# A change to a kernel

A Trainium2 kernel in raw Bass. Each change is traced through the code before it is run; then its result is given, and at the end why.

## The inputs

The reference program's inputs, by name, type and shape:

~~~text
x: float32 [128, 128, 256]
ctx_1024: float32 [128, 128, 256]
L0_xattn_ln1_g: float32 [256]
L0_xattn_ln1_b: float32 [256]
L0_xattn_ln2_g: float32 [256]
L0_xattn_ln2_b: float32 [256]
L0_xattn_ln3_g: float32 [256]
L0_xattn_ln3_b: float32 [256]
L0_xattn_a1_wq: float32 [256, 256]
L0_xattn_a1_wk: float32 [256, 256]
L0_xattn_a1_wv: float32 [256, 256]
L0_xattn_a1_wo: float32 [256, 256]
L0_xattn_a1_bo: float32 [256]
L0_xattn_a2_wq: float32 [256, 256]
L0_xattn_a2_wk: float32 [256, 256]
L0_xattn_a2_wv: float32 [256, 256]
L0_xattn_a2_wo: float32 [256, 256]
L0_xattn_a2_bo: float32 [256]
L0_xattn_ff_w1: float32 [256, 2048]
L0_xattn_ff_b1: float32 [2048]
L0_xattn_ff_w2: float32 [1024, 256]
L0_xattn_ff_b2: float32 [256]
L0_xattn_d_q1: float32 [1]
L0_xattn_d_k1: float32 [1]
L0_xattn_d_v1: float32 [1]
L0_xattn_d_w1: float32 [1]
L0_xattn_d_q2: float32 [1]
L0_xattn_d_k2: float32 [1]
L0_xattn_d_v2: float32 [1]
L0_xattn_d_w2: float32 [1]
~~~

## The kernel

This version passes the check below. Parts that the changes do not touch are left out, as marked.

~~~python
from contextlib import ExitStack
import concourse.bass as bass
from concourse import mybir
F32, F32R, BF16, F16 = mybir.dt.float32, mybir.dt.float32r, mybir.dt.bfloat16, mybir.dt.float16
I8, U8, U16, I32 = mybir.dt.int8, mybir.dt.uint8, mybir.dt.uint16, mybir.dt.int32
ALU = mybir.AluOpType
ACT = mybir.ActivationFunctionType
AX = mybir.AxisListType
P = 128
NB, D, H = 128, 256, 16
DH = D // H
C = D // P
GS = 4
TOK = GS * P
NG = NB // GS
FF = 4 * D
FB = FF // P
EPS = 1e-5
SCALE = DH ** -0.5
STEPS = 16
LOOP = 10
ACT_SUMS = (2, 2, 2, 1, 1, 1, 0, 1, 0, 1, 0, 1, 0, 1, 2, 2)
JOBS = [
    [("ctxT", 0), ("ctxT", 1), ("down", 2), ("wo2", 2)],
    [("k2", 0), ("down", 3)],
    [("k2", 1), ("v2", 0), ("wo2", 3)],
    [("v2", 1)],
    [("ln2T", 0), ("ln2T", 1), ("wo1", 0)],
    [("ln3T", 0), ("ln3T", 1), ("q2", 0), ("q2", 1)],
    [("gate", 0), ("gate", 1)],
    [("wo1", 1), ("up", 0), ("up", 1), ("ln1T", 0), ("ln1T", 1)],
    [("q1", 0), ("gate", 2), ("gate", 3)],
    [("wo1", 2), ("up", 2), ("up", 3)],
    [("q1", 1), ("gate", 4), ("gate", 5)],
    [("wo1", 3), ("up", 4), ("up", 5)],
    [("k1", 0), ("gate", 6), ("gate", 7)],
    [("up", 6), ("up", 7), ("k1", 1)],
    [("v1", 0), ("down", 0), ("wo2", 0)],
    [("v1", 1), ("down", 1), ("wo2", 1)],
]
FIRST_FULL = 3
NL = 3
SLOT = {job: n for n, job in enumerate(job for step in JOBS for job in step)}
def group_of(kind, arg):
    if kind in ("ln1T", "q1", "k1", "v1"):
        return 1
    if kind == "wo1":
        return 0
    if kind in ("ctxT", "k2", "v2", "ln2T", "q2"):
        return -1
    if kind == "wo2":
        return -1 if arg < 2 else -2
    if kind == "down":
        return -2 if arg < 2 else -3
    return -2
class Iteration:
    def __init__(self, i, like):
        self.i, self.like = i, like
        self.jobs = {}
        for step in JOBS:
            for kind, arg in step:
                if 0 <= like + group_of(kind, arg) < NG:
                    self.jobs[kind, arg] = len(self.jobs)
    def has(self, offset):
        return 0 <= self.like + offset < NG
    def step_jobs(self, t):
        return [j for j in JOBS[t] if j in self.jobs]
    def jobs_before(self):
        first = min(self.like, FIRST_FULL)
        before = sum(len(Iteration(k, k).jobs) for k in range(-1, first))
        if self.like <= FIRST_FULL:
            return before
        full = len(Iteration(FIRST_FULL, FIRST_FULL).jobs)
        if self.like < NG - 1:
            return (self.i - FIRST_FULL) * full + before
        return (NG - 1 - FIRST_FULL) * full + before + sum(len(Iteration(k, k).jobs) for k in range(NG - 1, self.like))
    def job(self, kind, arg):
        return self.jobs_before() + self.jobs[kind, arg]
    def bank(self, kind, arg):
        return SLOT[kind, arg] % NL
    def uses(self, b):
        return sum(self.bank(*j) == b for j in self.jobs)
    def turn_of(self, kind, arg):
        return sum(self.bank(*j) == self.bank(kind, arg) for j in self.jobs if self.jobs[j] < self.jobs[kind, arg])
    def has_duo(self, t):
        return self.has(0) if t < STEPS // 2 else self.has(-1)
    def duo(self, t):
        if self.like == 0:
            return t
        if self.like == NG:
            return STEPS * (NG - 1) + t
        return self.i * STEPS + (t - STEPS // 2)
    def earlier(self):
        return Iteration(self.i - 1, self.like - 1)
    def ahead(self, t):
        return (self, t) if t < STEPS else (Iteration(self.i + 1, self.like + 1), t - STEPS)
    def back(self, t):
        return (self, t) if t >= 0 else (self.earlier(), t + STEPS)
def build(nc, a, out):
    ctx = ExitStack()
    with ctx:
        def sb(name, shape, dt):
            return ctx.enter_context(nc.sbuf_tensor(name, shape, dt))
        def sem(name):
            return ctx.enter_context(nc.semaphore(name))
        def split(name, shape):
            return sb(name + "_hi", shape, F32R), sb(name + "_lo", shape, F32R)
        W = {k: split(k, [P, C, D]) for k in ("q1", "k1", "v1", "q2", "k2", "v2")}
        W["w1"] = split("w1", [P, C, 2 * FF])
        WO = {k: sb(k, [P, C, D], F32) for k in ("wo1", "wo2")}
# ... lines 111 to 119 left out
        v1_bias = sb("v1_bias", [P, D], F32)
        qk_bias = sb("qk_bias", [P, 3, C], F32)
        ff_bias = sb("ff_bias", [P, 2 * FB], F32)
        half_parity = sb("half_parity", [P, 2], F32)
        ident_f = sb("ident_f", [P, P], F32)
        minus_half = sb("minus_half", [P, GS], F32)
        xin = sb("xin", [P, GS, D], F32)
        xr = sb("xr", [P, GS, D], F32)
        xa = sb("xa", [P, GS, D], F32)
        xb2 = sb("xb2", [P, GS, D], F32)
        x2 = sb("x2", [P, GS, D], F32)
        xb3 = sb("xb3", [P, GS, D], F32)
        bn = sb("bn", [P, 3, GS, 6], F32)
        mv = sb("mv", [P, 3, GS, 2], F32)
        var_eps = sb("var_eps", [P, 3, GS], F32)
        rstd = sb("rstd", [P, 3, GS], F32)
        neg_mean = sb("neg_mean", [P, 3, GS], F32)
        offset = sb("offset", [P, 3, GS], F32)
        hq_hi, hq_lo = split("hq", [P, C, TOK])
        hf_hi, hf_lo = split("hf", [P, C, TOK])
        q8 = sb("q8", [P, 2, 2, TOK], I8)
        v8 = sb("v8", [P, 2, D], I8)
        qb = [sb(f"qb{s}", [P, C, TOK], BF16) for s in (1, 2)]
        km = [sb(f"km{s}", [P, C, 2, TOK], BF16) for s in (1, 2)]
        vp = [sb(f"vp{s}", [P, GS, 2, H // 2, 32], BF16) for s in (1, 2)]
        o = sb("o", [P, 2, C, P], F32)
        gelu = sb("gelu", [P, 4, TOK], F32)
# ... lines 147 to 154 left out
        S = ctx.enter_context(nc.psum_tensor("S", [P, 4, 512], F32))
        O = ctx.enter_context(nc.psum_tensor("O", [P, 512], F32))
        L = [ctx.enter_context(nc.psum_tensor(f"L{b}", [P, 512], F32)) for b in range(NL)]
        par_in = sem("par_in"); w_in = sem("w_in"); const_done = sem("const_done"); const_pool = sem("const_pool")
        par_done = sem("par_done"); w_raw_used = sem("w_raw_used"); w_step = sem("w_step")
        x_in = sem("x_in"); ctx_in = sem("ctx_in"); xr_in = sem("xr_in"); out_done = sem("out_done")
        job_done = sem("job_done")
        emptied = [sem(f"emptied{b}") for b in range(NL)]
# ... lines 163 to 165 left out
        pt_in = [sem(f"pt_in{r}") for r in range(2)]; o_done = sem("o_done")
        hi_done = {k: sem(f"{k}_hi") for k in ("ctxT", "ln1T", "ln2T", "ln3T")}
        bn_done = [sem(f"bn_done{s}") for s in (1, 2, 3)]
        mv_done = [sem(f"mv_done{s}") for s in (1, 2, 3)]
# ... lines 170 to 173 left out
        v_cast = [sem(f"v_cast{s}") for s in (1, 2)]
        xb1_done = sem("xb1_done"); xb2_done = sem("xb2_done")
        xb3_done = sem("xb3_done")
        w2_in = sem("w2_in")
        pool_waited = sem("pool_waited"); dve_waited = sem("dve_waited"); sp_waited = sem("sp_waited")
        x_v = a["x"].rearrange("(g b) s d -> g s b d", b=GS)
        ctx_v = a["ctx_1024"].rearrange("(g b) s d -> g s b d", b=GS)
        out_v = out.rearrange("(g b) s d -> g s b d", b=GS)
        def of_group(view, g):
            if isinstance(g, int):
                return view[g]
            return view[bass.ds(g, 1)].rearrange("o s b d -> (o s) b d")
        def wait(eng, s, value):
            if not isinstance(value, int) or value > 0:
                eng.wait_ge(s, value)
        def run(eng, body):
            for i in range(-1, FIRST_FULL):
                body(Iteration(i, i))
            with eng.Fori(FIRST_FULL, NG - 1) as i:
                body(Iteration(i, LOOP))
            for i in range(NG - 1, NG + 3):
                body(Iteration(i, i))
        def used_before(it, b):
            first = min(it.like, FIRST_FULL)
            before = sum(Iteration(k, k).uses(b) for k in range(-1, first))
            if it.like <= FIRST_FULL:
                return before
            full = Iteration(FIRST_FULL, FIRST_FULL).uses(b)
            if it.like < NG - 1:
                return (it.i - FIRST_FULL) * full + before
            return (NG - 1 - FIRST_FULL) * full + before + sum(Iteration(k, k).uses(b) for k in range(NG - 1, it.like))
        def wait_emptied(eng, it, kind, arg):
            b = it.bank(kind, arg)
            eng.wait_ge(emptied[b], used_before(it, b) + it.turn_of(kind, arg) + 1)
        def wait_bank(eng, it, kind, arg):
            b = it.bank(kind, arg)
            wait(eng, emptied[b], used_before(it, b) + it.turn_of(kind, arg))
        def wait_all_before(eng, it):
            for b in range(NL):
                wait(eng, emptied[b], used_before(it, b))
        def wait_x2(eng, it):
            wait_emptied(eng, it, "wo2", 3)
            if it.bank("wo2", 2) != it.bank("wo2", 3):
                wait_emptied(eng, it, "wo2", 2)
        def unit(it, t):
            if it.like == 0:
                return t // 2
            if it.like == NG:
                return (STEPS * (NG - 1) + t) // 2
            return it.i * (STEPS // 2) + (t - STEPS // 2) // 2
        def wo_unit(it, kind, s):
            if kind == "wo1":
                return it, 2 * s
            return (it, 8 + 2 * s) if s < 2 else (it.earlier(), 8 + 2 * s)
        def cast_order(kind, arg):
            return {"q1": 0, "k1": 2, "k2": 0, "q2": 2}[kind] + arg
        block = ctx.enter_context(nc.Block())
        stage = ex[:, :, :].rearrange("p r n -> p (r n)")
        w_dram = {
            "q1": "a1_wq", "k1": "a1_wk", "v1": "a1_wv", "wo1": "a1_wo",
            "q2": "a2_wq", "k2": "a2_wk", "v2": "a2_wv", "wo2": "a2_wo",
        }
        PIECES = [["q1", "k1", "v1", "wo1"], ["q2", "k2", "v2", "wo2"], ["w1", 0], ["w1", 1]]
        @block.sync
        def _(sp):
            sp.sem_inc(out_done, 16)
            with nc.allow_non_contiguous_dma(reason="small parameters, once"):
                for s in range(3):
                    sp.dma_start(ln_g[:, s, :], a[f"ln{s + 1}_g"].rearrange("(c p) -> p c", p=P)).then_inc(par_in, 16)
                    sp.dma_start(ln_b[:, s, :], a[f"ln{s + 1}_b"].rearrange("(c p) -> p c", p=P)).then_inc(par_in, 16)
                for n, k in enumerate(("q1", "k1", "v1", "w1", "q2", "k2", "v2", "w2")):
                    sp.dma_start(delta[:, n:n + 1], a[f"d_{k}"].rearrange("(o n) -> o n", o=1).to_broadcast([P, 1])).then_inc(par_in, 16)
                for n, k in enumerate(("a1_bo", "a2_bo", "ff_b2")):
                    sp.dma_start(bias_row[:, n, :], a[k].rearrange("(o n) -> o n", o=1).to_broadcast([P, D])).then_inc(par_in, 16)
                sp.dma_start(ff_bias[:, :], a["ff_b1"].rearrange("(m p) -> p m", p=P)).then_inc(par_in, 16)
            for n, piece in enumerate(PIECES):
                wait(sp, w_step, n)
                if piece[0] == "w1":
                    sp.dma_start(stage, a["ff_w1"][piece[1] * P:(piece[1] + 1) * P, :]).then_inc(w_in, 64)
                else:
                    for j, k in enumerate(piece):
                        sp.dma_start(stage[:, j * C * D:(j + 1) * C * D].rearrange("p (c n) -> p c n", c=C),
                                     a[w_dram[k]].rearrange("(c p) n -> p c n", p=P)).then_inc(w_in, 16)
            sp.dma_start(W2[:, :, :], a["ff_w2"].rearrange("(f p) n -> p f n", p=P)).then_inc(w2_in, 16)
            def store(it, g, s):
                wait_emptied(sp, it, "down", 2 * s)
                sp.sem_inc(sp_waited, 1)
                wait_emptied(sp, it, "down", 2 * s + 1)
                sp.sem_inc(sp_waited, 1)
                sp.dma_start(of_group(out_v, g)[:, 2 * s:2 * s + 2, :], xb3[:, 2 * s:2 * s + 2, :]).then_inc(out_done, 16)
            def turn(it, t):
                n, r = it.duo(t), t % 2
                sp.wait_ge(norm_done, n + 1)
                sp.sem_inc(sp_waited, 1)
                wait(sp, pv_done, n - 1)
                sp.sem_inc(sp_waited, 1)
                sp.dma_start_transpose(pt[:, r, :, :], pn[:, r, :].bitcast(F16)).then_inc(pt_in[r], 16)
            def body(it):
                i = it.i
                for t in range(STEPS):
                    b, bt = it.back(t - 2)
                    if b.has_duo(bt):
                        turn(b, bt)
                    if t == 1 and it.earlier().has(-2):
                        store(it.earlier(), i - 3, 0)
                    if t == 1 and it.has(1):
                        wait(sp, job_done, it.job("ctxT", 1) + 1 if it.has(-1) else it.jobs_before())
                        sp.sem_inc(sp_waited, 1)
                        sp.dma_start(xin[:, :, :], of_group(x_v, i + 1)).then_inc(x_in, 16)
                    if t == 3 and it.has(-3):
                        store(it, i - 3, 1)
                    if t == 8 and it.has(0):
                        wait(sp, job_done, it.job("ln1T", 1) + 1 if it.has(1) else it.job("ctxT", 1) + 1)
                        sp.sem_inc(sp_waited, 1)
                        sp.dma_start(xin[:, :, :], of_group(ctx_v, i)).then_inc(ctx_in, 16)
                    if t == 13 and it.has(1):
                        if it.has(0):
                            wait_emptied(sp, it, "wo1", 3)
                            sp.sem_inc(sp_waited, 1)
                            wait_emptied(sp, it, "wo1", 2)
                        sp.sem_inc(sp_waited, 1)
                        sp.dma_start(xr[:, :, :], of_group(x_v, i + 1)).then_inc(xr_in, 16)
            run(sp, body)
            sp.wait_ge(out_done, NG * 2 * 16 + 16)
        @block.tensor
        def _(pe):
            bias_wide = gelu[:, 0, 0:C * P].rearrange("p (c n) -> p c n", c=C)
            pe.wait_ge(par_done, 1)
            for n, piece in enumerate(PIECES):
                pe.wait_ge(w_in, 64 * (n + 1))
                if piece[0] == "q1":
                    for j in range(2):
                        for m in range(C):
# ... lines 307 to 310 left out
                    for c in range(C):
                        last = pe.matmul(L[1][:, 0:D], bias_wide[:, c, :], stage[:, (2 * C + c) * D:(2 * C + c + 1) * D],
                                         start=c == 0, stop=c == C - 1)
                elif piece[0] == "q2":
                    for m in range(C):
                        for c in range(C):
# ... lines 317 to 326 left out
            def transposes(it, kind, c, src):
                for s in range(GS):
                    last = pe.transpose(L[it.bank(kind, c)][:, s * P:(s + 1) * P], src[:, s, c * P:(c + 1) * P], ident_f[:, :])
                last.then_inc(job_done, 1)
            def three_passes(dst, w, h, blocks, start_free=True):
                n = 0
                for c in range(blocks):
                    for x, y in ((0, 0), (0, 1), (1, 0)):
                        last = pe.matmul(dst, w(x, c), h(y, c), start=n == 0, stop=n == 3 * blocks - 1)
                        n += 1
                return last
            def feature_job(it, kind, arg, w, m, h):
                three_passes(L[it.bank(kind, arg)][:, :], lambda x, c: W[w][x][:, c, m * P:(m + 1) * P],
                             lambda y, c: h[y][:, c, :], C).then_inc(job_done, 1)
            def token_job(it, kind, arg, w, h, blocks):
                for s in range(2):
                    tok = slice((2 * arg + s) * P, (2 * arg + s + 1) * P)
                    last = three_passes(L[it.bank(kind, arg)][:, s * D:(s + 1) * D], lambda x, c: h[x][:, c, tok],
                                        lambda y, c: W[w][y][:, c, :], blocks)
                last.then_inc(job_done, 1)
            def whole_job(it, kind, arg, h, w, blocks):
                dst = L[it.bank(kind, arg)][:, 0:D]
                for c in range(blocks):
                    last = pe.matmul(dst, h(c), w(c), start=c == 0, stop=c == blocks - 1)
                last.then_inc(job_done, 1)
            hq, hf = (hq_hi, hq_lo), (hf_hi, hf_lo)
            def wait_transposed(it, kind, arg, source):
                for c in range(C):
                    if it.bank(source, c) != it.bank(kind, arg):
                        wait_emptied(pe, it, source, c)
            def job(it, kind, arg):
                i = it.i
                wait_bank(pe, it, kind, arg)
                if kind == "ctxT":
                    pe.wait_ge(ctx_in, (i - 1) * 16 + 16)
                    transposes(it, kind, arg, xin)
                elif kind == "ln1T":
                    pe.wait_ge(norm_x[0], i + 2)
                    transposes(it, kind, arg, xin)
                elif kind == "ln2T":
                    pe.wait_ge(norm_x[1], i)
                    transposes(it, kind, arg, xa)
                elif kind == "ln3T":
                    pe.wait_ge(norm_x[2], i - 1)
                    transposes(it, kind, arg, x2)
                elif kind in ("q1", "k1", "q2", "k2"):
                    wait_transposed(it, kind, arg, {"q1": "ln1T", "k1": "ln1T", "q2": "ln2T", "k2": "ctxT"}[kind])
                    feature_job(it, kind, arg, kind, arg, hq)
                elif kind in ("v1", "v2"):
                    wait_transposed(it, kind, arg, {"v1": "ln1T", "v2": "ctxT"}[kind])
                    token_job(it, kind, arg, kind, hq, C)
                elif kind in ("gate", "up"):
                    wait_transposed(it, kind, arg, "ln3T")
                    feature_job(it, kind, arg, "w1", arg + (FB if kind == "gate" else 0), hf)
                elif kind == "down":
                    if arg < 2:
                        wait_emptied(pe, it, "up", FB - 2)
                        wait_emptied(pe, it, "up", FB - 1)
                    tok = slice(arg * P, (arg + 1) * P)
                    whole_job(it, kind, arg, lambda c: y[:, c, tok], lambda c: W2[:, c, :], FB)
                else:
                    src, step = wo_unit(it, kind, arg)
                    pe.wait_ge(o_done, unit(src, step) + 1)
                    r = (step // 2) % 2
                    whole_job(it, kind, arg, lambda c: o[:, r, c, :], lambda c: WO[kind][:, c, :], C)
            def scores(it, t):
                n, att, s, hf_ = it.duo(t), t // 8, t // 2 % GS, t % 2
                wait(pe, exp_done, (n - 1) * 2)
                pe.wait_ge(qk_cast[att], (it.i - att + 1) * 4)
                for q in range(2):
                    p = 2 * hf_ + q
                    rows = slice(32 * p, 32 * p + 32)
                    for c in range(C):
                        last = pe.matmul(S[:, p, c * 256:(c + 1) * 256].rearrange("p (h k) -> p h k", h=2),
                                         qb[att][rows, c, s * P:(s + 1) * P], km[att][rows, c, :, s * P:(s + 1) * P],
                                         start=True, stop=True)
                last.then_inc(scores_done, 1)
            def pv(it, t):
                n, att, s, hf_, r = it.duo(t), t // 8, t // 2 % GS, t % 2, t % 2
                if hf_ == 0:
                    wait(pe, o_done, unit(it, t))
# ... lines 408 to 417 left out
            def body(it):
                for t in range(STEPS):
                    f, ft = it.ahead(t + 1)
                    if t % 2 == 0 and f.has_duo(ft):
                        scores(f, ft)
                    b, bt = it.back(t - 2)
                    jobs = it.step_jobs(t)
                    head = 0 if t % 2 == 0 and jobs and jobs[0][0][:2] == "wo" else 1
                    for j in jobs[:head]:
                        job(it, *j)
                    tail = 3 if jobs and jobs[0][0].endswith("T") else 2
                    for j in jobs[head:tail]:
                        job(it, *j)
                    f, ft = it.ahead(t + 2)
                    if t % 2 == 0 and f.has_duo(ft):
                        scores(f, ft)
                    for j in jobs[tail:]:
                        job(it, *j)
                    if b.has_duo(bt):
                        pv(b, bt)
            run(pe, body)
        @block.scalar
        def _(act):
            scale_reg = [act.alloc_register(f"score_scale{s}") for s in (1, 2)]
            act.wait_ge(par_done, 1)
            for s in range(2):
                act.reg_load(scale_reg[s], score_scale[0:1, s:s + 1].bitcast(I32))
            def exps(it, t, q):
                n, r, att = it.duo(t), t % 2, t // 8
                if q == 0:
                    act.wait_ge(shift_done, n + 1)
                    wait(act, norm_done, n - 1)
                for h in range(4 * q, 4 * q + 4):
                    kw = {"accum_out": total[:, r, h:h + 1]} if q >= 2 - ACT_SUMS[t] else {}
                    last = act.activation(ex[:, r, h * P:(h + 1) * P], S[:, 2 * r + q, (h % 4) * P:(h % 4 + 1) * P],
                                          ACT.Exp, bias=shift[:, r, h:h + 1], scale=scale_reg[att], **kw)
                last.then_inc(exp_done, 1)
            def o_out(it, t):
                act.wait_ge(pv_done, it.duo(t) + 1)
                act.activation(o[:, t // 2 % 2, :, :].rearrange("p c n -> p (c n)"), O[:, 0:C * P],
                               ACT.Copy, scale=2.0 ** 24).then_inc(o_done, 1)
            def job(it, kind, arg):
                i, bank = it.i, it.bank(kind, arg)
                if kind in ("ctxT", "ln1T", "ln2T", "ln3T"):
                    act.wait_ge(job_done, it.job(kind, arg) + 1)
                    dst = hf_hi if kind == "ln3T" else hq_hi
                    act.activation(dst[:, arg, :], L[bank][:, :], ACT.Copy).then_inc(hi_done[kind], 1)
                elif kind in ("q1", "k1", "q2", "k2"):
                    st = int(kind[1]) - 1
                    g = i + group_of(kind, arg)
                    k = cast_order(kind, arg)
                    act.wait_ge(job_done, it.job(kind, arg) + 1)
                    wait(act, qk_cast[st], g * 4 + k - 1)
                    col = {"q1": 0, "k1": 1, "q2": 2}.get(kind)
                    bias = 0.0 if col is None else qk_bias[:, col, arg:arg + 1]
                    act.activation(q8[:, st, k % 2, :], L[bank][:, :], ACT.Identity, bias=bias).then_inc(emptied[bank], 1)
                elif kind == "gate":
                    act.wait_ge(job_done, it.job(kind, arg) + 1)
                    act.activation(gelu[:, arg % 4, :], L[bank][:, :], ACT.Gelu,
                                   bias=ff_bias[:, FB + arg:FB + arg + 1]).then_inc(emptied[bank], 1)
            def ln_norm(st, x, g):
                act.wait_ge(rstd_done[st], g + 1)
                for s in range(GS):
                    last = act.activation(x[:, s, :], x[:, s, :], ACT.Identity, scale=rstd[:, st, s:s + 1],
                                          bias=offset[:, st, s:s + 1])
                last.then_inc(norm_x[st], 1)
            def layer_norms(it, t):
                i = it.i
                if t == 3 and it.has(-1):
                    act.wait_ge(xb2_done, i)
                    ln_norm(1, xa, i - 1)
                if t == 2 and it.has(1):
                    ln_norm(0, xin, i + 1)
                if t == 4 and it.has(-2):
                    act.wait_ge(xb3_done, i - 1)
                    ln_norm(2, x2, i - 2)
            def body(it):
                for t in range(STEPS):
                    jobs = it.step_jobs(t)
                    early = 2 if jobs and jobs[0][0].endswith("T") else 0
                    for q in range(2):
                        if it.has_duo(t):
                            exps(it, t, q)
                        if q == 0:
                            for j in jobs[:early]:
                                job(it, *j)
                    b, bt = it.back(t - 3)
                    if bt % 2 and b.has_duo(bt):
                        o_out(b, bt)
                    for j in jobs[early:]:
                        job(it, *j)
                    layer_norms(it, t)
            run(act, body)
        @block.vector
        def _(dve):
            done = [0]
            def chain(ins):
                ins.then_inc(const_done, 1)
                done[0] += 1
                dve.wait_ge(const_done, done[0])
# ... lines 518 to 538 left out
            dve.memset(pn[:, :, :], 0).then_inc(par_done, 1)
            def split_weight(name, src, sel, scale):
                hi, lo = W[name]
                for c, col in scale:
                    last = dve.tensor_scalar(src[:, c], src[:, c], col, None, ALU.mult)
                if scale:
                    chain(last)
                chain(dve.tensor_copy(sel(hi), src))
                return dve.tensor_tensor(sel(lo), src, sel(hi).bitcast(F32), ALU.subtract)
            used = 0
            for n, piece in enumerate(PIECES):
# ... lines 550 to 561 left out
                if piece[0] == "w1":
                    c = piece[1]
                    last = split_weight("w1", stage.rearrange("p (c n) -> p c n", c=1), lambda x: x[:, c:c + 1, :],
                                 [(0, ln_g[:, 2, c:c + 1])])
                else:
                    for j, k in enumerate(piece):
                        src = stage[:, j * C * D:(j + 1) * C * D].rearrange("p (c n) -> p c n", c=C)
# ... lines 569 to 576 left out
            def heads(ap):
                return ap.rearrange("p (h k) -> p h k", k=P)
            def row_max(it, t):
                n, r = it.duo(t), t % 2
                dve.wait_ge(scores_done, n + 1)
                wait(dve, exp_done, (n - 1) * 2)
                dve.tensor_reduce(negmax[:, r, :], heads(S[:, 2 * r:2 * r + 2, :].rearrange("p a n -> p (a n)")), AX.X, ALU.max,
                                  negate=True).then_inc(max_done, 1)
            def max_shift(it, t):
                n, r = it.duo(t), t % 2
                dve.wait_ge(max_done, n + 1)
                dve.tensor_scalar(shift[:, r, :], negmax[:, r, :], score_scale[:, t // 8:t // 8 + 1], None,
                                  ALU.mult).then_inc(shift_done, 1)
            def total_count(it, t):
                made = [k for k in range(STEPS) if ACT_SUMS[k] < 2]
                done = len([k for k in made if k <= t])
                half = len([k for k in made if k < STEPS // 2])
                if it.like == 0:
                    return done
                return it.i * len(made) - (len(made) - half) + done - (half if it.like == NG else 0)
            def row_sum(it, t):
                n, r = it.duo(t), t % 2
                dve.wait_ge(exp_done, (n + 1) * 2)
                m = 8 - 4 * ACT_SUMS[t]
                if m:
                    dve.tensor_reduce(total[:, r, 0:m], heads(ex[:, r, 0:m * P]), AX.X, ALU.add).then_inc(total_done, 1)
            def sum_inverse(it, t):
                n, r = it.duo(t), t % 2
                if ACT_SUMS[t] < 2:
                    dve.wait_ge(total_done, total_count(it, t))
                wait(dve, norm_done, n - 1)
                dve.reciprocal(inv_total[:, r, :], total[:, r, :]).then_inc(inv_done, 1)
            def cast(it, kind, arg):
                st = int(kind[1]) - 1
                k = cast_order(kind, arg)
                wait_emptied(dve, it, kind, arg)
                last_scores(it, st)
                src = q8[:, st, k % 2, :]
                if kind[0] == "q":
                    dve.tensor_copy(qb[st][:, arg, :], src).then_inc(qk_cast[st], 1)
                else:
                    dve.tensor_scalar(km[st][:, arg, 0, :], src, half_parity[:, 0:1], None, ALU.mult)
                    dve.tensor_scalar(km[st][:, arg, 1, :], src, half_parity[:, 1:2], None,
                                      ALU.mult).then_inc(qk_cast[st], 1)
            def job(it, kind, arg):
                i, bank = it.i, it.bank(kind, arg)
                g = i + group_of(kind, arg)
                if kind in ("ctxT", "ln1T", "ln2T", "ln3T"):
                    dve.wait_ge(job_done, it.job(kind, arg) + 1)
                    dve.wait_ge(hi_done[kind], g * C + arg + 1)
                    hi, lo = (hf_hi, hf_lo) if kind == "ln3T" else (hq_hi, hq_lo)
                    dve.tensor_tensor(lo[:, arg, :], L[bank][:, :], hi[:, arg, :].bitcast(F32),
                                      ALU.subtract).then_inc(emptied[bank], 1)
                elif kind in ("v1", "v2"):
                    st = int(kind[1]) - 1
                    dve.wait_ge(job_done, it.job(kind, arg) + 1)
                    wait(dve, v_cast[0], v_casts(it, st, arg, 0))
                    wait(dve, v_cast[1], v_casts(it, st, arg, 1))
                    src = L[bank][:, :].rearrange("p (s n) -> p s n", s=2)
                    if st == 0:
                        dve.tensor_tensor(v8[:, :, :], src, v1_bias[:, :].unsqueeze(1).to_broadcast([P, 2, D]),
                                          ALU.add).then_inc(emptied[bank], 1)
                    else:
                        dve.tensor_copy(v8[:, :, :], src).then_inc(emptied[bank], 1)
                    wait_emptied(dve, it, kind, arg)
                    last_products(it, st)
                    for par in range(2):
                        v_in = v8[:, :, :].rearrange("p s (a h d) -> p s a h d", h=2, d=DH)[:, :, :, par, :]
                        v_out = vp[st][:, 2 * arg:2 * arg + 2, par, :, par * DH:(par + 1) * DH]
                        last = dve.tensor_copy(v_out, v_in)
                    last.then_inc(v_cast[st], 1)
                elif kind == "wo1":
                    dve.wait_ge(job_done, it.job(kind, arg) + 1)
                    dve.wait_ge(xb1_done, g + 1)
                    dve.tensor_tensor(xa[:, arg, :], L[bank][:, 0:D], xr[:, arg, :], ALU.add).then_inc(emptied[bank], 1)
                elif kind == "wo2":
                    dve.wait_ge(job_done, it.job(kind, arg) + 1)
                    dve.wait_ge(xb2_done, g + 1)
                    dve.tensor_tensor(x2[:, arg, :], L[bank][:, 0:D], xb2[:, arg, :], ALU.add).then_inc(emptied[bank], 1)
                elif kind == "up":
                    dve.wait_ge(job_done, it.job(kind, arg) + 1)
                    wait_emptied(dve, it, "gate", arg)
                    dve.scalar_tensor_tensor(out=y[:, arg, :], in0=L[bank][:, :], scalar=ff_bias[:, arg:arg + 1],
                                             in1=gelu[:, arg % 4, :], op0=ALU.add, op1=ALU.mult).then_inc(emptied[bank], 1)
                elif kind == "down":
                    dve.wait_ge(job_done, it.job(kind, arg) + 1)
                    dve.wait_ge(xb3_done, g + 1)
                    dve.tensor_tensor(xb3[:, arg, :], L[bank][:, 0:D], xb3[:, arg, :], ALU.add).then_inc(emptied[bank], 1)
            def v_casts(it, st, arg, other):
                if other == st:
                    return (it.i + (1 if st == 0 else -1)) * 2 + arg
                if st == 0:
                    return it.i * 2 if it.has(-1) else 0
                return (it.i + 1) * 2 if it.has(0) else NG * 2
            def last_scores(it, st):
                if st == 0 and it.has(0):
                    dve.wait_ge(scores_done, it.duo(7) + 1)
                if st == 1 and it.earlier().has(-1):
                    dve.wait_ge(scores_done, it.earlier().duo(15) + 1)
            def last_products(it, st):
                if st == 0 and it.has(0):
                    dve.wait_ge(pv_done, it.duo(7) + 1)
                if st == 1 and it.earlier().has(-1):
                    dve.wait_ge(pv_done, it.earlier().duo(15) + 1)
            def ln_stats(it, st, x, g):
                for s in range(GS):
                    last = dve.bn_stats(bn[:, st, s, :], x[:, s, :])
                last.then_inc(bn_done[st], 1)
                dve.wait_ge(bn_done[st], g + 1)
                dve.sem_inc(dve_waited, 1)
                for s in range(GS):
                    last = dve.bn_aggr(mv[:, st, s, :], bn[:, st, s, :])
                last.then_inc(mv_done[st], 1)
            def late(it, t, kind, arg):
                jobs = it.step_jobs(t)
                n = len(jobs)
                while n > 0 and jobs[n - 1][0] in ("wo1", "wo2", "down") and jobs[n - 1] != ("wo2", 3):
                    n -= 1
                return (kind, arg) in jobs[n:]
            def layer_norms(it, t):
                i = it.i
                if t == 0 and it.has(-1):
                    wait_all_before(dve, it)
                    ln_stats(it, 1, xa, i - 1)
                if t == 2 and it.has(-2):
                    wait_x2(dve, it)
                    ln_stats(it, 2, x2, i - 2)
                if t == 1 and it.has(1):
                    dve.wait_ge(x_in, (i + 2) * 16)
                    ln_stats(it, 0, xin, i + 1)
            def body(it):
                for t in range(STEPS):
                    b1, t1 = it.back(t - 1)
                    if b1.has_duo(t1):
                        row_sum(b1, t1)
                    for j in b1.step_jobs(t1):
                        if late(b1, t1, *j):
                            job(b1, *j)
                    if b1.has_duo(t1):
                        sum_inverse(b1, t1)
                    f, ft = it.ahead(t + 1)
                    if f.has_duo(ft):
                        row_max(f, ft)
                    jobs = [j for j in it.step_jobs(t) if not late(it, t, *j)]
                    turns = 2 if jobs and jobs[0][0].endswith("T") else 0
                    if t % 2 and jobs and jobs[0][0] == "wo1":
                        turns = 1
                    for j in jobs[:turns]:
                        job(it, *j)
                    if f.has_duo(ft):
                        max_shift(f, ft)
                    for kind, arg in b1.step_jobs(t1):
                        if kind in ("q1", "k1", "q2", "k2"):
                            cast(b1, kind, arg)
                    for j in jobs[turns:]:
                        job(it, *j)
                    layer_norms(it, t)
            run(dve, body)
        @block.gpsimd
        def _(pool):
            pool.memset(ident_f[:, :], 0.0).then_inc(const_pool, 1)
            pool.wait_ge(const_pool, 1)
            pool.affine_select(out=ident_f[:, :], in_=ident_f[:, :], compare_op=ALU.not_equal, fill=1.0, base=0,
                               pattern=[[-1, P]], channel_multiplier=1).then_inc(const_pool, 1)
            pool.wait_ge(par_done, 1)
            def normalise(it, t):
                n, r, att = it.duo(t), t % 2, t // 8
                pool.wait_ge(inv_done, n + 1)
                wait(pool, pt_in[r], unit(it, t) * 16)
                pool.sem_inc(pool_waited, 1)
                low = pn[:, r, :].bitcast(U8).rearrange("p (h k b) -> p h k b", k=P, b=2)
                for h in range(8):
                    last = pool.tensor_scalar(low[:, h, :, 0], ex[:, r, h * P:(h + 1) * P],
                                              inv_total[:, r, h:h + 1], inv_delta[:, 4 * att + 3:4 * att + 4],
                                              ALU.mult, ALU.mult)
                last.then_inc(norm_done, 1)
            def ln_rstd(it, st, g):
                pool.wait_ge(mv_done[st], g + 1)
                wait(pool, norm_x[st], g)
                pool.sem_inc(pool_waited, 1)
                pool.tensor_scalar(neg_mean[:, st, :], mv[:, st, :, 0], -1.0, None, ALU.mult)
                pool.tensor_scalar(var_eps[:, st, :], mv[:, st, :, 1], EPS, None, ALU.add).then_inc(eps_done[st], 1)
                pool.wait_ge(eps_done[st], 2 * g + 1)
                pool.tensor_tensor(rstd[:, st, :], var_eps[:, st, :], minus_half[:, :], ALU.pow).then_inc(eps_done[st], 1)
                pool.wait_ge(eps_done[st], 2 * g + 2)
                pool.tensor_tensor(offset[:, st, :], neg_mean[:, st, :], rstd[:, st, :], ALU.mult).then_inc(rstd_done[st], 1)
            def with_bias(dst, src, n):
                return pool.tensor_tensor(dst[:, :, :], src[:, :, :], bias_row[:, n, :].unsqueeze(1).to_broadcast([P, GS, D]),
                                          ALU.add)
            def body(it):
                i = it.i
                for t in range(STEPS):
                    b1, t1 = it.back(t - 1)
                    if t == 0 and it.has(0):
                        pool.wait_ge(xr_in, (i + 1) * 16)
                        with_bias(xr, xr, 0).then_inc(xb1_done, 1)
                    if b1.has_duo(t1):
                        normalise(b1, t1)
                    if t == 1 and it.has(-1):
                        ln_rstd(it, 1, i - 1)
                    if t == 1 and it.has(1):
                        ln_rstd(it, 0, i + 1)
                    if t == 2 and it.has(-1):
                        if it.has(-2):
                            wait_x2(pool, it)
                        else:
                            wait_all_before(pool, it)
                        with_bias(xb2, xa, 1).then_inc(xb2_done, 1)
                    if t == 3 and it.has(-2):
                        ln_rstd(it, 2, i - 2)
                        wait_x2(pool, it)
                        pool.wait_ge(out_done, (i - 2) * 32 + 16)
                        with_bias(xb3, x2, 2).then_inc(xb3_done, 1)
            run(pool, body)
_INS = ["x", "ctx_1024", "ln1_g", "ln1_b", "ln2_g", "ln2_b", "ln3_g", "ln3_b", "a1_wq", "a1_wk", "a1_wv", "a1_wo", "a1_bo",
        "a2_wq", "a2_wk", "a2_wv", "a2_wo", "a2_bo", "ff_w1", "ff_b1", "ff_w2", "ff_b2",
        "d_q1", "d_k1", "d_v1", "d_w1", "d_q2", "d_k2", "d_v2", "d_w2"]
def kernel(**inputs):
    import numpy as np
    import concourse.bacc as bacc
    from concourse.bass_utils import run_bass_kernel_spmd
    nc = bacc.Bacc("TRN2", target_bir_lowering=False, num_devices=1)
    arrays, aps = {}, {}
    for name in _INS:
        full = name if name in ("x", "ctx_1024") else "L0_xattn_" + name
        arr = np.ascontiguousarray(inputs[full])
        arrays["in_" + name] = arr
        aps[name] = nc.dram_tensor("in_" + name, arr.shape, mybir.dt.from_np(arr.dtype), kind="ExternalInput").ap()
    out = nc.dram_tensor("out", (NB, P, D), F32, kind="ExternalOutput").ap()
# ... lines 806 to 808 left out
~~~

## The check

Each version is built for the chip and then run in the instruction-level simulator with its race detector on. The run must end, and the outputs must be finite and agree with the reference within bounds. A version can fail by a data race, a semaphore race, a deadlock, NaN or inf, wrong values, a read of memory that it has not written, or a refusal by the build. The simulator fills memory that was never written with NaN and refuses most reads of bytes that still belong to an earlier tile.

## Change 1, to the kernel above

~~~diff
--- before.py
+++ after.py
@@ -19,24 +19,24 @@
 SCALE = DH ** -0.5
 STEPS = 16
 LOOP = 10
-ACT_SUMS = (2, 2, 2, 1, 1, 1, 0, 1, 0, 1, 0, 1, 0, 1, 2, 2)
+ACT_SUMS = (2, 2, 2, 2, 1, 1, 1, 0, 1, 0, 1, 0, 1, 0, 1, 2)
 JOBS = [
-    [("ctxT", 0), ("ctxT", 1), ("down", 2), ("wo2", 2)],
-    [("k2", 0), ("down", 3)],
-    [("k2", 1), ("v2", 0), ("wo2", 3)],
-    [("v2", 1)],
-    [("ln2T", 0), ("ln2T", 1), ("wo1", 0)],
-    [("ln3T", 0), ("ln3T", 1), ("q2", 0), ("q2", 1)],
-    [("gate", 0), ("gate", 1)],
-    [("wo1", 1), ("up", 0), ("up", 1), ("ln1T", 0), ("ln1T", 1)],
-    [("q1", 0), ("gate", 2), ("gate", 3)],
-    [("wo1", 2), ("up", 2), ("up", 3)],
-    [("q1", 1), ("gate", 4), ("gate", 5)],
-    [("wo1", 3), ("up", 4), ("up", 5)],
-    [("k1", 0), ("gate", 6), ("gate", 7)],
-    [("up", 6), ("up", 7), ("k1", 1)],
-    [("v1", 0), ("down", 0), ("wo2", 0)],
-    [("v1", 1), ("down", 1), ("wo2", 1)],
+    [("ctxT", 0), ("ctxT", 1), ("down", 1)],
+    [("k2", 0), ("wo2", 2)],
+    [("k2", 1), ("v2", 0)],
+    [("v2", 1), ("wo2", 3)],
+    [("ln2T", 0), ("ln2T", 1), ("down", 2)],
+    [("q2", 0), ("q2", 1), ("wo1", 0)],
+    [("ln3T", 0), ("ln3T", 1), ("down", 3)],
+    [("wo1", 1), ("gate", 0), ("gate", 1)],
+    [("up", 0), ("up", 1), ("ln1T", 0), ("ln1T", 1)],
+    [("wo1", 2), ("gate", 2), ("gate", 3), ("q1", 0)],
+    [("up", 2), ("up", 3), ("q1", 1)],
+    [("wo1", 3), ("gate", 4), ("gate", 5)],
+    [("up", 4), ("up", 5), ("k1", 0)],
+    [("k1", 1), ("gate", 6), ("gate", 7)],
+    [("up", 6), ("up", 7), ("v1", 0), ("wo2", 0)],
+    [("v1", 1), ("wo2", 1), ("down", 0)],
 ]
 FIRST_FULL = 3
 NL = 3
@@ -51,7 +51,7 @@
     if kind == "wo2":
         return -1 if arg < 2 else -2
     if kind == "down":
-        return -2 if arg < 2 else -3
+        return -2 if arg < 1 else -3
     return -2
 class Iteration:
     def __init__(self, i, like):
@@ -129,6 +129,8 @@
         xb2 = sb("xb2", [P, GS, D], F32)
         x2 = sb("x2", [P, GS, D], F32)
         xb3 = sb("xb3", [P, GS, D], F32)
+        h2 = sb("h2", [P, GS, D], F32)
+        h3 = sb("h3", [P, GS, D], F32)
         bn = sb("bn", [P, 3, GS, 6], F32)
         mv = sb("mv", [P, 3, GS, 2], F32)
         var_eps = sb("var_eps", [P, 3, GS], F32)
@@ -256,7 +258,7 @@
                                      a[w_dram[k]].rearrange("(c p) n -> p c n", p=P)).then_inc(w_in, 16)
             sp.dma_start(W2[:, :, :], a["ff_w2"].rearrange("(f p) n -> p f n", p=P)).then_inc(w2_in, 16)
             def store(it, g, s):
-                wait_emptied(sp, it, "down", 2 * s)
+                wait_emptied(sp, it.earlier() if s == 0 else it, "down", 2 * s)
                 sp.sem_inc(sp_waited, 1)
                 wait_emptied(sp, it, "down", 2 * s + 1)
                 sp.sem_inc(sp_waited, 1)
@@ -274,15 +276,15 @@
                     b, bt = it.back(t - 2)
                     if b.has_duo(bt):
                         turn(b, bt)
-                    if t == 1 and it.earlier().has(-2):
-                        store(it.earlier(), i - 3, 0)
                     if t == 1 and it.has(1):
                         wait(sp, job_done, it.job("ctxT", 1) + 1 if it.has(-1) else it.jobs_before())
                         sp.sem_inc(sp_waited, 1)
                         sp.dma_start(xin[:, :, :], of_group(x_v, i + 1)).then_inc(x_in, 16)
                     if t == 3 and it.has(-3):
+                        store(it, i - 3, 0)
+                    if t == 8 and it.has(-3):
                         store(it, i - 3, 1)
-                    if t == 8 and it.has(0):
+                    if t == 10 and it.has(0):
                         wait(sp, job_done, it.job("ln1T", 1) + 1 if it.has(1) else it.job("ctxT", 1) + 1)
                         sp.sem_inc(sp_waited, 1)
                         sp.dma_start(xin[:, :, :], of_group(ctx_v, i)).then_inc(ctx_in, 16)
@@ -365,10 +367,10 @@
                     transposes(it, kind, arg, xin)
                 elif kind == "ln2T":
                     pe.wait_ge(norm_x[1], i)
-                    transposes(it, kind, arg, xa)
+                    transposes(it, kind, arg, h2)
                 elif kind == "ln3T":
                     pe.wait_ge(norm_x[2], i - 1)
-                    transposes(it, kind, arg, x2)
+                    transposes(it, kind, arg, h3)
                 elif kind in ("q1", "k1", "q2", "k2"):
                     wait_transposed(it, kind, arg, {"q1": "ln1T", "k1": "ln1T", "q2": "ln2T", "k2": "ctxT"}[kind])
                     feature_job(it, kind, arg, kind, arg, hq)
@@ -379,7 +381,7 @@
                     wait_transposed(it, kind, arg, "ln3T")
                     feature_job(it, kind, arg, "w1", arg + (FB if kind == "gate" else 0), hf)
                 elif kind == "down":
-                    if arg < 2:
+                    if arg == 0:
                         wait_emptied(pe, it, "up", FB - 2)
                         wait_emptied(pe, it, "up", FB - 1)
                     tok = slice(arg * P, (arg + 1) * P)
@@ -475,22 +477,20 @@
                     act.wait_ge(job_done, it.job(kind, arg) + 1)
                     act.activation(gelu[:, arg % 4, :], L[bank][:, :], ACT.Gelu,
                                    bias=ff_bias[:, FB + arg:FB + arg + 1]).then_inc(emptied[bank], 1)
-            def ln_norm(st, x, g):
+            def ln_norm(st, dst, x, g):
                 act.wait_ge(rstd_done[st], g + 1)
                 for s in range(GS):
-                    last = act.activation(x[:, s, :], x[:, s, :], ACT.Identity, scale=rstd[:, st, s:s + 1],
+                    last = act.activation(dst[:, s, :], x[:, s, :], ACT.Identity, scale=rstd[:, st, s:s + 1],
                                           bias=offset[:, st, s:s + 1])
                 last.then_inc(norm_x[st], 1)
             def layer_norms(it, t):
                 i = it.i
-                if t == 3 and it.has(-1):
-                    act.wait_ge(xb2_done, i)
-                    ln_norm(1, xa, i - 1)
-                if t == 2 and it.has(1):
-                    ln_norm(0, xin, i + 1)
-                if t == 4 and it.has(-2):
-                    act.wait_ge(xb3_done, i - 1)
-                    ln_norm(2, x2, i - 2)
+                if t == 2 and it.has(-1):
+                    ln_norm(1, h2, xa, i - 1)
+                if t == 5 and it.has(-2):
+                    ln_norm(2, h3, x2, i - 2)
+                if t == 6 and it.has(1):
+                    ln_norm(0, xin, xin, i + 1)
             def body(it):
                 for t in range(STEPS):
                     jobs = it.step_jobs(t)
@@ -648,10 +648,14 @@
                 elif kind == "wo1":
                     dve.wait_ge(job_done, it.job(kind, arg) + 1)
                     dve.wait_ge(xb1_done, g + 1)
+                    if arg == 0 and it.has(-1):
+                        dve.wait_ge(xb2_done, i)
                     dve.tensor_tensor(xa[:, arg, :], L[bank][:, 0:D], xr[:, arg, :], ALU.add).then_inc(emptied[bank], 1)
                 elif kind == "wo2":
                     dve.wait_ge(job_done, it.job(kind, arg) + 1)
                     dve.wait_ge(xb2_done, g + 1)
+                    if arg == 0 and it.has(-2):
+                        dve.wait_ge(xb3_done, i - 1)
                     dve.tensor_tensor(x2[:, arg, :], L[bank][:, 0:D], xb2[:, arg, :], ALU.add).then_inc(emptied[bank], 1)
                 elif kind == "up":
                     dve.wait_ge(job_done, it.job(kind, arg) + 1)
@@ -698,10 +702,10 @@
                 if t == 0 and it.has(-1):
                     wait_all_before(dve, it)
                     ln_stats(it, 1, xa, i - 1)
-                if t == 2 and it.has(-2):
+                if t == 3 and it.has(-2):
                     wait_x2(dve, it)
                     ln_stats(it, 2, x2, i - 2)
-                if t == 1 and it.has(1):
+                if t == 4 and it.has(1):
                     dve.wait_ge(x_in, (i + 2) * 16)
                     ln_stats(it, 0, xin, i + 1)
             def body(it):
@@ -767,26 +771,26 @@
                 i = it.i
                 for t in range(STEPS):
                     b1, t1 = it.back(t - 1)
-                    if t == 0 and it.has(0):
-                        pool.wait_ge(xr_in, (i + 1) * 16)
-                        with_bias(xr, xr, 0).then_inc(xb1_done, 1)
                     if b1.has_duo(t1):
                         normalise(b1, t1)
                     if t == 1 and it.has(-1):
                         ln_rstd(it, 1, i - 1)
-                    if t == 1 and it.has(1):
-                        ln_rstd(it, 0, i + 1)
-                    if t == 2 and it.has(-1):
+                    if t == 4 and it.has(-2):
+                        ln_rstd(it, 2, i - 2)
+                    if t == 4 and it.has(-1):
+                        wait_all_before(pool, it)
                         if it.has(-2):
                             wait_x2(pool, it)
-                        else:
-                            wait_all_before(pool, it)
                         with_bias(xb2, xa, 1).then_inc(xb2_done, 1)
-                    if t == 3 and it.has(-2):
-                        ln_rstd(it, 2, i - 2)
+                    if t == 5 and it.has(1):
+                        ln_rstd(it, 0, i + 1)
+                    if t == 12 and it.has(-2):
                         wait_x2(pool, it)
                         pool.wait_ge(out_done, (i - 2) * 32 + 16)
                         with_bias(xb3, x2, 2).then_inc(xb3_done, 1)
+                    if t == 15 and it.has(1):
+                        pool.wait_ge(xr_in, (i + 2) * 16)
+                        with_bias(xr, xr, 0).then_inc(xb1_done, 1)
             run(pool, body)
 _INS = ["x", "ctx_1024", "ln1_g", "ln1_b", "ln2_g", "ln2_b", "ln3_g", "ln3_b", "a1_wq", "a1_wk", "a1_wv", "a1_wo", "a1_bo",
         "a2_wq", "a2_wk", "a2_wv", "a2_wo", "a2_bo", "ff_w1", "ff_b1", "ff_w2", "ff_b2",
~~~

### Trace

1. Hunks in order.
 - ACT_SUMS: 16 entries, shifted; decides who fills `total`.
 - JOBS: still 48 jobs, new steps, so new SLOT and `L` banks.
 - group_of: only `down` 0 is -2; `down` 1 to 3 are -3.
 - New SBUF buffers `h2`, `h3`.
 - sp: store 0 takes `down` 0 from `it.earlier()` and moves to t=3; store 1 to t=8; ctx load to t=10.
 - PE: ln2T/ln3T read h2/h3; the `up` wait only for `down` 0.
 - ACT: ln_norm gains a destination; xb2/xb3 waits go; steps 2, 5, 6.
 - DVE: wo1 0 waits xb2_done, wo2 0 waits xb3_done; stats at t=3 and t=4.
 - Pool: xr bias at t=15, xb2 at t=4, xb3 at t=12, rstd steps move.

2. Space: h2 and h3 add 4·256·4 = 4096 bytes each, 8 KiB per partition. The printed large buffers, with y, ex, pn and pt sized from their uses, come near 173 KiB; about 208 KiB is usable by the Trainium skill's SBUF page. Some declarations are left out, but the margin is wide.

3. Slots: ctxT 0,1; down1 2; k2_0 3; wo2_2 4; k2_1 5; v2 6,7; wo2_3 8; ln2T 9,10; down2 11; q2 12,13; wo1_0 14; ln3T 15,16; down3 17; wo1_1 18; gate0,1 19,20; up0,1 21,22; ln1T 23,24; wo1_2 25; gate2,3 26,27; q1_0 28; up2,3 29,30; q1_1 31; wo1_3 32; gate4,5 33,34; up4,5 35,36; k1_0 37; k1_1 38; gate6,7 39,40; up6,7 41,42; v1_0 43; wo2_0 44; v1_1 45; wo2_1 46; down0 47. In a full trip each job waits on the job three slots back.

4. Can that wait cycle? The tight places are the `late` jobs, which DVE empties one step later. Step 0: ctxT1 waits on wo2_1 and down1 on down0; both are emptied at DVE step 0 before `row_max`, whose scores(1) PE issues first in step 0. Step 6: down3 waits on wo1_0, late at DVE step 6, ahead of row_max(7); scores(8) then wait for q2 casts, placed after ln3T and before DVE's remaining jobs. Step 7: gate1 waits on down3, late at DVE 7. Step 14: scores of the next duo 0 follow up6, up7; their k1_1 cast comes at DVE 14 ahead of up6. Step 15: down0 waits on wo2_0, late at DVE 15. No cycle.

5. Do wo jobs find `o`? wo1_0 at step 5 needs duo 1: pv at PE step 3, o_out at ACT step 4. wo2_0 at 14 needs duo 9: 11, then 12. wo2_3 at step 3 needs duo 15: PE step 1, ACT step 2. Reuse: unit 2 writes o[0] after pv at step 7, behind wo1_0 at 5; unit 6 after pv at 15, behind wo2_0 at 14; the next unit 1 after pv at 5, behind wo2_3 at 3. Each pair is ordered by PE's in-order completion.

6. Is the first loop trip's `it.earlier()` counted right? At i=3 it is Iteration(2, like 9), treated as full, although iteration 2 lacks down1, down2, down3 (slots 2, 11, 17, all bank 2). used_before comes out 3 low for bank 2, but turn_of for down0 (slot 47) counts those three. The sum is exact. The same cancellation holds for job numbers of wo2_1 and down0. At i=31, earlier is a genuinely full 30. Closed.

7. xa and h2. ACT reads raw xa at t=2 after rstd_done[1], which follows DVE stats and `wait_all_before`; it writes h2 before norm_x[1] reaches i, and PE waits for that value. Pool reads xa at t=4 after wait_all_before. wo1_0 overwrites xa: `dve.wait_ge(xb2_done, i)` covers Pool (group i-1 is increment i), and DVE's ln2T wait on job_done covers ACT through norm_x. The wait is for arg 0 only; args 1 to 3 follow on the same queue. The next h2 write follows ACT's own job_done wait for ln2T.

8. x2, h3. wo2_3 is never late, so it precedes stats at t=3. rstd at Pool t=4, norm at ACT t=5, ln3T at step 6 waiting norm_x[2] >= i-1, which group i-2 gives. wo2_0 (DVE 15) overwrites x2 after `xb3_done >= i-1`, supplied at Pool t=12. At i=1 there is no earlier reader and has(-2) is false; at i=32 the value is 31, given by group 30.

9. xb2 and xb3. Pool's xb2 write waits for wo2_2 and wo2_3 of group i-2, the last readers. xb3's write at i waits out_done >= (i-2)·32+16: the initial 16 plus two stores for groups 0 to i-3. i=2 needs 16, the initial increment. The stores wait for down0/1 (DVE steps 0 and 1) and down2/3 (5 and 7), and precede Pool t=12. The last trip, i=34, runs only down1 to 3 of group 31 and both stores.

10. xr and xin. xr loads at sp t=13 after wo1_3 and wo1_2; wo1_0/1 precede through PE's bank waits (up0 waits bank 0 after wo1_1). Pool t=15 waits (i+2)·16: i=-1 gives 16, one load. xin: x at t=1, stats 4, rstd 5, norm 6, ln1T step 8, ctx load at t=10 after ln1T 1. The order is kept; at i=31 it waits ctxT 1 instead.

11. y, gelu, q8. down1 to 3 read y up to step 6; up0 writes at step 8 after its job_done, behind down3 on PE. down0 waits for up6 and up7, and later downs follow it. gate4 reuses gelu[0]: its PE job waits for up3 emptied, after up0. q8 keeps cast order k2, q2 and q1, k1.

12. Totals: `made` is 11 with 4 in the first half. i=1, t=0: 11-7+0 = 4, correct. At i=32, t=8: 352-7+5-4 = 346, and 4+31·11+1 = 346.

13. Partial trips: at i=0 and 1, wo1_1 stands alone at step 7 and turns late; ln1T1 (bank 0) at step 8 waits for it, and DVE 8 does late jobs before ln1T. At i=1, step 14, wo2_0 precedes the scores; unit 8 is ready from ACT 12 and bank 2 was freed by k1_1 on ACT.

14. Forecast: no fault found. The riskiest new access is wo2_0 overwriting x2 with Pool's bias read moved to t=12, closed by `dve.wait_ge(xb3_done, i - 1)`. Remaining doubt lies in left-out lines such as pv's body. The change should pass.

Verdict before the run: it passes the check (chance of passing: 86 in 100).

### Result

The version passed the check. It also gave the right result on a Trainium2 chip.

## Why change 1 passed

A near version failed with a data race:

~~~text
RaceCondition: Single-core race (core 0)
WRITE(hq_hi) without proper synchronization with prior op READ(hq_hi) which is PE instruction #344, but this WRITE is only synchronized with PE instructions through #338.
Prior Instruction I-1140 :  PE Matmult out=[dt.float32@L2_set:[[512, 128], [1, 256]]] in=[dt.float32r@v2_lo_set:[[512, 128], [1, 256]], dt.float32r@hq_hi_set+256:[[1024, 128], [1, 128]]] start_tensor_calc=False stop_tensor_calc=False tile_size=(128, 128) tile_position=(0, 0) 
[cut]
~~~

From that version to this one:

~~~diff
--- before.py
+++ after.py
@@ -24,7 +24,7 @@
     [("ctxT", 0), ("ctxT", 1), ("down", 1)],
     [("k2", 0), ("wo2", 2)],
-    [("k2", 1), ("down", 2)],
-    [("v2", 0), ("wo2", 3)],
-    [("ln2T", 0), ("ln2T", 1), ("v2", 1)],
+    [("k2", 1), ("v2", 0)],
+    [("v2", 1), ("wo2", 3)],
+    [("ln2T", 0), ("ln2T", 1), ("down", 2)],
     [("q2", 0), ("q2", 1), ("wo1", 0)],
     [("ln3T", 0), ("ln3T", 1), ("down", 3)],
~~~

The place that could most easily have broken is `hq_hi`, one buffer filled in turn by ctxT, ln2T and ln1T. v2 must read the context contents before ln2T replaces them. ACT's copy into `dst[:, arg, :]` waits only on `job_done` reaching `it.job(kind, arg) + 1`. That covers PE jobs up to that transpose and none issued later.

In the near version the step was `("ln2T", 0), ("ln2T", 1), ("v2", 1)`, so v2 1 followed both transposes on PE. The message's read of `v2_lo` and `hq_hi_set+256` into L2 is the second matmul of v2 1: token 256, second pass. The writer is not named. It is likely ACT's copy for ln2T 0, since "only synchronized with PE instructions through #338" fits the end of that job: four transposes of ln2T 1 and one matmul stand before #344.

Here `[("v2", 1), ("wo2", 3)]` precedes `("ln2T", 0), ("ln2T", 1), ("down", 2)`. The same wait now covers v2 1, because matmuls complete in program order (the Trainium skill, TensorE). DVE's `hq_lo` write waits on the same count. The other readers are also issued before the next transposes: q2 at step 5 before ln1T at 8, v1 1 at step 15 before the next ctxT.

The rule, from the code: every reader of the old `hq` must be issued before the transpose whose count releases the overwrite.

The trace in hindsight. The outcome was right, but the trace never tested `hq_hi` or `hq_lo`, where the near version broke. Step 11 checked y, gelu and q8 only. Step 3's slots do place v2 at 6 and 7 ahead of ln2T at 9 and 10, but no step drew the order of accesses from that. Steps 4 to 10 closed the bank waits, `o`, `xa`, `x2`, `xb2`, `xb3`, `xr` and `xin`; the recounts agree, 346 in step 12 included.

Step 2 rested on assumed sizes for buffers declared in left-out lines; the build settles that the space suffices. Step 14's doubt about pv's unprinted body is settled only as far as the simulator and the chip run passed.

To carry over. When a job schedule is reordered around a buffer reused for several operands, list every reader of the old contents on the engine that runs the jobs and check that each is issued before the job whose completion count releases the overwrite.
